# A change to a kernel

A Trainium2 kernel in raw Bass. Each change is traced through the code before it is run; then its result is given, and at the end why.

## The inputs

The reference program's inputs, by name, type and shape:

~~~text
x: float32 [3125, 128]
src: int32 [53125]
dst: int32 [53125]
edge_attr_32: float32 [53125, 32]
L0_gnn_W: float32 [128, 128]
L0_gnn_att: float32 [256]
L0_gnn_bias: float32 [128]
L1_gnn_Wq: float32 [128, 128]
L1_gnn_bq: float32 [128]
L1_gnn_Wk: float32 [128, 128]
L1_gnn_bk: float32 [128]
L1_gnn_Wv: float32 [128, 128]
L1_gnn_bv: float32 [128]
L1_gnn_We: float32 [32, 8]
L1_gnn_be: float32 [8]
L1_gnn_Wo: float32 [128, 128]
L1_gnn_bo: float32 [128]
L1_gnn_gamma: float32 [128]
L1_gnn_beta: float32 [128]
~~~

## The kernel

This version passes the check below. Parts that the changes do not touch are left out, as marked.

~~~python
from contextlib import ExitStack
import concourse.bass as bass
from concourse import mybir
F32 = mybir.dt.float32
BF16 = mybir.dt.bfloat16
I32 = mybir.dt.int32
ALU = mybir.AluOpType
ACT = mybir.ActivationFunctionType
AX = mybir.AxisListType
NODES, EDGES, F, ED, H = 3125, 53125, 128, 32, 8
DH = F // H
P = 128
BN = 125
BLOCKS = NODES // BN
TILES = -(-EDGES // P)
FULL = EDGES // P
REST = EDGES - FULL * P
GV = P // H
GROUPS = -(-(TILES + BLOCKS - 1) // GV)
VISITS = GROUPS * GV
# ... lines 21 to 25 left out
QV = 4
VP = 112
VK = VISITS // VP
GK = VP // GV
SLOT = DH + 2
W0 = F + H
W1 = 2 * F
ROW = 2 * P + 2
ATTR_C = 16
AG = -(-TILES // ATTR_C)
PAD_DST = 4000
BIG = float(2 ** 100)
LOW = -BIG
# ... lines 39 to 44 stand in the diff
def gnn_kernel(nc, x, src, dst, edge_attr, w0, att, bias0, wq, bq, wk, bk, wv, bv, we, be, wo, bo, gamma,
               beta, out):
    ctx = ExitStack()
    def sb(name, shape, dt=F32):
        return ctx.enter_context(nc.sbuf_tensor(name, shape, dt))
    def sem(name):
        return ctx.enter_context(nc.semaphore(name))
    def wait(eng, s, value):
        if not isinstance(value, int) or value > 0:
            if isinstance(s, Signal):
                eng.wait_ge(s.s, s.base + value)
            else:
                eng.wait_ge(s, value)
    with ctx:
        edge_rows = nc.dram_tensor("edge_rows", (TILES + 1, ROW), I32, kind="Internal").ap()
# ... lines 60 to 63 left out
        xs = sb("xs", [BN, BLOCKS, F])
        hn = sb("hn", [BN, BLOCKS, F])
        h0b = sb("h0b", [P, VISITS * H])
        h0 = h0b[0:BN, 0:BLOCKS * W0].rearrange("p (b f) -> p b f", f=W0)
        ebias = h0b[:, 0:VISITS * H].rearrange("p (v h) -> p v h", h=H)
        nd = sb("nd", [BN, BLOCKS, 2 * H])
        nd3 = sb("nd3", [BN, BLOCKS, 3, 2 * H], BF16)
        acc = sb("acc", [BN, BLOCKS, H * SLOT])
# ... lines 72 to 74 left out
        G = sb("G", [P, UNROLL, GV, W1])
# ... lines 76 to 79 left out
        work2 = G[0:BN, :, :, :].rearrange("p u v f -> p (u v f)")[:, BLOCKS * F:2 * BLOCKS * F].rearrange(
            "p (b f) -> p b f", f=F)
        bias_v = G[0:VP, :, :, :].rearrange("p u v f -> p (u v f)")[:, 8192:8192 + VK * P * H].rearrange(
            "p (k e h) -> p k e h", k=VK, h=H)
        rows_i = G[0:VP, :, :, :].rearrange("p u v f -> p (u v f)")[:, 0:VK * ROW].bitcast(I32).rearrange(
            "p (k r) -> p k r", k=VK)
        S = sb("S", [P, UNROLL, GV, BN])
        ST_ = sb("ST", [P, GV, P])
        ST = ST_[0:BN, :, :]
        ST_b = ST_[0:BN, :, :].rearrange("p v e -> p (v e)").bitcast(BF16)[:, 0:GV * P].rearrange("p (v e) -> p v e", v=GV)
        PV = sb("PV", [P, GV, H, SLOT])
# ... lines 91 to 95 left out
        def views(tensor, start, shapes):
            made, at = [], start
            for parts, shape, dt in shapes:
                size = 1
                for d in shape:
                    size *= d
                v = tensor[0:parts, at:at + size]
                if dt is not F32:
                    v = v.bitcast(dt)
                names = "abc"[:len(shape)]
                made.append(v.rearrange(f"p ({' '.join(names)}) -> p {' '.join(names)}", **dict(zip(names, shape)))
                            if len(shape) > 1 else v)
                at += size
# ... lines 109 to 117 stand in the diff
            (BN, (6, BLOCKS * H), F32), (VP, (VK, ROW), F32)))
        nst = nst_.rearrange("p k (b h) -> p k b h", h=H)
        pen = sb("pen", [P, GROUPS, P + 1], BF16)
        pcur = sb("pcur", [P, UNROLL, P + 1], BF16)
        idx_all = sb("idx_all", [P, VISITS + UNROLL * GV], I32)
        idx_stage = sb("idx_stage", [P, UNROLL, GV], I32)
# ... lines 124 to 144 left out
        attrT = sb("attrT", [P, QV * P])
        ident = sb("ident", [P, P])
        ones = sb("ones", [P, P])
# ... lines 148 to 156 stand in the diff
        Hsel = sb("Hsel", [P, H])
        E0 = sb("E0", [P, H])
        pad_i = sb("pad_i", [1, 2, P + 2], I32)
        FL = sb("FL", [TILES // QV, 2, QV])
        vstat = sb("vstat", [VP, 10, VK])
        tidx = sb("tidx", [VP, VK], I32)
        chain_b = sb("chain_b", [VP, 2, VK, H])
        w0n = sb("w0n", [F, F])
        attc = sb("attc", [P, 2])
        attblk = sb("attblk", [P, 2 * H])
        WA = sb("WA", [P, F + 2 * H])
        Wqkv = sb("Wqkv", [P, 3 * F])
        Wo = sb("Wo", [P, F])
        WeBD = sb("WeBD", [P, QV, H])
# ... lines 171 to 191 stand in the diff
        s_penfree = sem("pen_bank_free")
        s_idx0 = sem("first_indices")
        s_watt, s_wps, s_wc = sem("att_blocks"), sem("weights_products"), sem("weights_ready")
        s_tab = [sem("table0_out"), sem("table1_out")]
        s_ebout, s_ebin, s_ebt, s_ebe = sem("bias_rows_out"), sem("bias_rows_in"), sem("bias_transposed"), sem("bias_copied")
        s_ebfin = sem("bias_complete")
        s_out = sem("out_written")
        s_self, s_hp, s_kvb, s_hrelu, s_xbeta, s_norm, s_res = (sem(n) for n in (
# ... lines 200 to 206 stand in the diff
                         carry=GROUPS, u_done=GROUPS, hop2=GROUPS, cc_mul=GROUPS, cc_done=GROUPS, f_done=GROUPS,
                         m_done=GROUPS, dd_ready=2 * GROUPS, p_ready=GROUPS, ps_ready=GROUPS, pT=GROUPS, pcols=GROUPS,
                         pv_ready=QUARTERS, mm_done=SUMMED, acc_added=SUMMED, df=2 * GROUPS, r8_ready=GROUPS,
# ... lines 210 to 212 left out
        class Layer:
            def __init__(self, n):
                self.sem = {k: sem(f"{k}_{n}") for k in NODE_SEMS} | loop_sem
                self.base = {k: (n == 1) * v for k, v in LOOP_SEMS.items()}
            def __getitem__(self, k):
                return Signal(self.sem[k], self.base.get(k, 0))
        L = [Layer(0), Layer(1)]
# ... lines 220 to 223 left out
        NODE_SEMS = NODE_SEMS[:5]
# ... lines 225 to 245 left out
        def attr_done(q):
            return min(q + 1, AG) if isinstance(q, int) else q + 1
        def restages(g):
# ... lines 249 to 263 stand in the diff
                         dst[FULL * P - 1:EDGES].rearrange("(a c) -> a c", a=1)).then_inc(s_er, 16)
            sp.dma_start(edge_rows[0:1, P:P + 1], pad_i[0:1, 0, P:P + 1]).then_inc(s_er, 16)
            sp.dma_start(edge_rows[FULL:FULL + 1, REST:P], pad_i[0:1, 0, 0:P - REST]).then_inc(s_er, 16)
# ... lines 267 to 277 stand in the diff
                wait(sp, L[0]["feat_out"], n + 1)
                sp.dma_start(table0_v[:, b0:b0 + nb, :], h0[:, b0:b0 + nb, :]).then_inc(s_tab[0], 16)
            sp.wait_ge(s_tail, 32)
            sp.wait_ge(s_penfree, -(-GROUPS // 3))
            def step(g, u, i, new, mid, old):
                if not has_attr(g, new):
                    return
                wait(sp, a_T, g - UNROLL + 1)
                to = attr_in[:, u, :]
                for lo, hi in ((0, 112), (112, 127)):
                    sp.dma_start(to[lo:hi, :],
                                 bass.AP(tensor=edge_attr.tensor, offset=lo * TILES * ED + g * (ATTR_C * ED),
                                         ap=[[TILES * ED, hi - lo], [1, ATTR_C * ED]])).then_inc(s_attr[u], 16)
# ... lines 291 to 311 left out
        def _(pool):
            n = [0]
            Rep4 = Rep.rearrange("p r (v h) -> p r v h", h=H)
            def then(ins):
                n[0] += 1
                ins.then_inc(s_pool, 1)
                pool.wait_ge(s_pool, n[0])
            pool.memset(pad_i[0:1, 0, 0:P], 0).then_inc(s_pool, 1)
            pool.memset(pad_i[0:1, 0, P:P + 2], -1).then_inc(s_pool, 1)
            pool.memset(pad_i[0:1, 1, :], PAD_DST).then_inc(s_pool, 1)
            pool.memset(ones[:, :], 1.0).then_inc(s_pool, 1)
            n[0] = 4
            then(pool.memset(dst_nat, NODES - 1))
            pool.sem_inc(s_const, 1)
            pool.memset(ident[:, :], 0.0).then_inc(s_pool, 1)
            pool.memset(HselT[:, :, :], 0.0).then_inc(s_pool, 1)
            pool.memset(Rep, 0.0).then_inc(s_pool, 1)
            n[0] += 3
# ... lines 330 to 338 stand in the diff
                                    base=0, pattern=[[0, H]], channel_multiplier=1))
            pool.sem_inc(s_const, 1)
            then(pool.affine_select(out=HselT[:, :, :], in_=HselT[:, :, :], compare_op=ALU.not_equal, fill=1.0,
                                    base=0, pattern=[[0, GV], [-1, H]], channel_multiplier=1))
            then(pool.affine_select(out=Rep4, in_=Rep4, compare_op=ALU.not_equal, fill=1.0,
                                    base=0, pattern=[[-GV, GK], [-1, GV], [0, H]], channel_multiplier=1))
            for t, w, k in ((headmask, H, DH), (Vsel, GV, H)):
                then(pool.affine_select(out=t[:, :], in_=ones[:, 0:w], compare_op=ALU.is_ge, fill=0.0,
                                        base=0, pattern=[[-k, w]], channel_multiplier=1))
                then(pool.affine_select(out=t[:, :], in_=t[:, :], compare_op=ALU.is_ge, fill=0.0,
                                        base=k - 1, pattern=[[k, w]], channel_multiplier=-1))
            pool.sem_inc(s_const, 1)
            pool.wait_ge(s_er, 160)
            pool.wait_ge(s_tidx, 1)
# ... lines 353 to 358 stand in the diff
                    wait(pool, s["idx_staged"], g - (UNROLL - 1))
                    for j in range(new):
                        wait(pool, s["pv_ready"], 4 * (g - UNROLL) + j + 1)
                        pool.sem_inc(s_go, 1)
                        for v in range(QV * j, QV * j + QV):
                            pool.indirect_dma_start(
                                G[:, u, v, 0:w], None, table,
                                bass.IndirectOffsetOnAxis(ap=idx_stage[:, u, v:v + 1], axis=0)
# ... lines 367 to 370 left out
            gathers(0, table0, W0)
# ... lines 372 to 383 left out
            for b0, nb in CHUNKS:
                wait(pool, L[1]["kv_copied"], b0 + nb)
                pool.tensor_tensor(kv[:, b0:b0 + nb, :], kv[:, b0:b0 + nb, :],
                                   rowv[:, 2:4, :].rearrange("p k f -> p (k f)").unsqueeze(1).to_broadcast([BN, nb, 2 * F]),
                                   ALU.add).then_inc(s_kvb, 1)
            pool.wait_ge(s_tab[1], 16 * len(CHUNKS))
            pool.wait_ge(s_ebt, VK * H)
# ... lines 391 to 393 left out
            for n, (b0, nb) in enumerate(CHUNKS):
                b = slice(b0, b0 + nb)
                pool.wait_ge(s_norm, n + 1)
# ... lines 397 to 414 stand in the diff
            act.wait_ge(s_vte, 2)
            act.activation(idx_stage[:, :, :].rearrange("p u v -> p (u v)"), idx_all[:, 0:UNROLL * GV], ACT.Copy).then_inc(s_idx0, 1)
            act.wait_ge(s_vt, 3)
            for k, w in enumerate((H * SLOT, F, 3 * 2 * H)):
                act.activation(offs[k], ex[0][0:1, 0:VISITS], ACT.Copy, scale=float(w)).then_inc(s_vte, 1)
            act.wait_ge(s_vt, 4)
            for k in range(2):
                to = chain_pen[:, k, :].rearrange("p (g v) -> p g v", v=GV)
                act.activation(to[:, :, ::-1] if k else to, bank[4 + k][0:H, 0:VISITS].rearrange("p (g v) -> p g v", v=GV),
                               ACT.Copy, scale=BIG).then_inc(s_vte, 1)
            act.wait_ge(s_vt, 5)
            act.activation(first_lid[:, :], sm[0:H, 256:256 + GROUPS], ACT.Copy).then_inc(s_vte, 1)
            def deviations(s, c, source, scrap):
                wait(act, s["xc"], c + 1)
                b0, nb = CHUNKS[c]
                for b in range(b0, b0 + nb):
                    last = act.activation(scrap[:, b, :], source[:, b, :], ACT.Square, bias=st[:, 1, b:b + 1],
                                          accum_out=st[:, 2, b:b + 1])
                last.then_inc(s.sem["sq"], 1)
            def root(s, c):
                wait(act, s["var"], c + 1)
                b0, nb = CHUNKS[c]
                act.activation(st[:, 4, b0:b0 + nb], st[:, 3, b0:b0 + nb], ACT.Sqrt).then_inc(s.sem["std"], 1)
            def transposed(s, n, used, count, rectify=True):
                wait(act, s["hT_ps"], n + 1)
# ... lines 440 to 465 stand in the diff
                wait(act, s_penfree, c - 1)
                act.activation(prod[:, c % 2, 0:ng * (P + 2)], ms[c % 2][:, 0:ng * (P + 2)], ACT.Copy,
                               scale=BIG).then_inc(s_pene, 1)
            def layer(n):
                s = L[n]
                pen_f = pen[:, :, :].rearrange("p g e -> p (g e)")
                def evac(g, j):
                    wait(act, s["t_done"], 4 * g + j + 1)
                    wait(act, s["expanded"], 4 * (g - 1) + j + 1)
                    act.activation((ST if n else ST_b)[:, QV * j:QV * j + QV, :],
                                   tp[j % 2][0:BN, :].rearrange("p (v e) -> p v e", v=QV), ACT.Copy).then_inc(s.sem["st_ready"], 1)
# ... lines 477 to 540 left out
                        act.activation(kv[:, b, :], feat_bank(b)[0:BN, F:3 * F], ACT.Copy).then_inc(L[1].sem["kv_copied"], 1)
# ... lines 542 to 546 left out
            def msgs_transposed(n):
# ... lines 548 to 550 left out
                act.activation(HT[:, n % 2, 0:nb * BN], tp[n % 2][:, 0:nb * BN], ACT.Copy).then_inc(s_fTe, 1)
            msgs_transposed(0)
            msgs_transposed(1)
            for k in range(len(CHUNKS) + 1):
                if k + 2 < len(CHUNKS):
                    msgs_transposed(k + 2)
                if k < len(CHUNKS):
                    deviations(F_, k, hn, work3)
                if k:
                    root(F_, k - 1)
        @block.tensor
# ... lines 562 to 578 stand in the diff
                last = pe.transpose(tp[0][:, VP * k:VP * k + VP], rows_f[:, k, 0:P], iv)
            last.then_inc(s_vt, 1)
            pe.wait_ge(s_vlid, 1)
            for k in range(VK):
                last = pe.transpose(tp[1][:, VP * k:VP * k + VP], lid_v[:, k, :], iv)
            last.then_inc(s_vt, 1)
            for k in range(VK):
                last = pe.matmul(ex[0][0:1, VP * k:VP * k + VP], vstat[:, 5, k:k + 1], iv, start=True, stop=True)
            last.then_inc(s_vt, 1)
            for m in range(2):
                for k in range(VK):
                    last = pe.matmul(bank[4 + m][0:H, VP * k:VP * k + VP],
                                     chain_b[:, m, k, :], iv, start=True, stop=True)
# ... lines 592 to 614 stand in the diff
                wait(pe, s_pene, c - 1)
                for g in range(3 * c, min(3 * c + 3, GROUPS)):
                    last = pe.matmul(ms[c % 2][:, (g % 3) * (P + 2):(g % 3 + 1) * (P + 2)],
                                     Rep[:, g % GK, :], rows_f[:, g // GK, P:ROW],
                                     start=True, stop=True)
                last.then_inc(s_pent, 1)
            def layer(n):
# ... lines 622 to 624 left out
                def one_hot_T(g, u, j):
                    wait(pe, s["S_ready"], 4 * g + j + 1)
                    wait(pe, s["st_ready"], 4 * g + j - 1)
                    for k in range(QV):
                        last = pe.transpose(tp[j % 2][0:BN, k * P:k * P + P], S[:, u, QV * j + k, :], ident[:, :])
# ... lines 630 to 657 left out
                def step(g, u, i, new, mid, old):
# ... lines 659 to 717 left out
                    if n == 0 and has_attr(g, new):
                        pe.wait_ge(s_attr[u], 48 * (i + 1))
                        wait(pe, a_Te, g)
                        for k in range(QV):
                            last = pe.transpose(ex[1][:, k * P:k * P + P], attr_in[:, u, k * P:k * P + P], ident[:, :])
                        last.then_inc(a_T, 1)
                    if mid:
# ... lines 725 to 728 left out
                        pe.transpose(sT[:, 2 * P:3 * P], EP[:, 0, :], ident[:, :]).then_inc(s.sem["pT"], 1)
                        wait(pe, s["r8_ready"], q + 1)
                        wait(pe, s["ohf_ready"], q + 1)
                        pe.matmul(sm[0:BN, 128:128 + H], OHF[:, :], R8[:, :], start=True, stop=True).then_inc(s.sem["al_mm"], 1)
                    if 2 * old > 7:
                        sums(g, u, 7)
                    if n == 0 and has_attr(g, new):
                        wait(pe, a_Te, g + 1)
                        wait(pe, a_out, g)
                        wait(pe, s["al_ready"], g)
                        for k in range(QV):
                            last = pe.matmul(sm[:, 256 + 32 * k:256 + 32 * k + 32], attrT[:, k * P:k * P + P],
# ... lines 741 to 747 stand in the diff
            for n, (b0, nb) in enumerate(CHUNKS):
                transposes(L[1], n, b0, nb)
                wait(pe, L[1]["hT"], n + 1)
                for k in range(nb):
                    wait(pe, L[1]["feat_out"], m - FEAT_BANKS + 1)
                    pe.matmul(feat_bank(m)[0:BN, 0:3 * F], HT[:, n % 2, k * BN:k * BN + BN], Wqkv[:, :],
                              start=True, stop=True).then_inc(L[1].sem["feat_done"], 1)
                    m += 1
            wait(pe, L[1]["feat_out"], BLOCKS)
            pe.wait_ge(s_ebin, 16 * VK)
# ... lines 758 to 762 left out
            for n, (b0, nb) in enumerate(CHUNKS):
                pe.wait_ge(s_fin_on, n + 1)
                wait(pe, s_fTe, n - 1)
                for k in range(nb):
                    last = pe.transpose(tp[n % 2][:, k * BN:k * BN + BN], work2[:, b0 + k, :], ident[0:BN, 0:BN])
                last.then_inc(s_fT, 1)
                pe.wait_ge(s_fTe, n + 1)
                wait(pe, s_fh, n - 1)
                for k in range(nb):
                    last = pe.matmul(ex[n % 2][0:BN, k * F:k * F + F], HT[:, n % 2, k * BN:k * BN + BN], Wo[:, :],
                                     start=True, stop=True)
                last.then_inc(s_fo, 1)
        @block.vector
        def _(ve):
            n_v = [0]
            def then(ins):
                n_v[0] += 1
# ... lines 780 to 829 stand in the diff
                ve.tensor_scalar(st[:, 1, b], st[:, 0, b], -1.0 / F, None, op0=ALU.mult).then_inc(s.sem["xc"], 1)
            def variance(s, c):
                b = slice(CHUNKS[c][0], sum(CHUNKS[c]))
                wait(ve, s["sq"], c + 1)
                ve.tensor_scalar(st[:, 3, b], st[:, 2, b], 1.0 / F, 1e-5, op0=ALU.mult, op1=ALU.add).then_inc(s.sem["var"], 1)
            def normalise(s, c, source, to):
                b0, nb = CHUNKS[c]
                wait(ve, s["std"], c + 1)
                then(ve.reciprocal(st[:, 5, b0:b0 + nb], st[:, 4, b0:b0 + nb]))
                for b in range(b0, b0 + nb):
# ... lines 840 to 872 stand in the diff
            ve.scalar_tensor_tensor(nd[:, :, H:2 * H], nst[:, 0, :, :], SLOPE, nst[:, 0, :, :], op0=ALU.mult,
                                    op1=ALU.max).then_inc(s_v, 1)
            n_v[0] += 1
            ve.wait_ge(s_v, n_v[0])
            then(ve.tensor_copy(nd3[:, :, 0, :], nd[:, :, :]))
            then(ve.tensor_tensor(nd[:, :, :], nd[:, :, :], nd3[:, :, 0, :], ALU.subtract))
# ... lines 879 to 884 stand in the diff
                d = prod[:, c % 2, 0:ng * (P + 2)].rearrange("p (g e) -> p g e", g=ng)
                ve.tensor_tensor(pen[:, 3 * c:3 * c + ng, :], d[:, :, 0:P + 1], d[:, :, 1:P + 2], ALU.subtract).then_inc(s_penfree, 1)
            ve.wait_ge(s_penfree, -(-GROUPS // 3))
            ve.wait_ge(s_vte, 8)
            ve.wait_ge(s_bz, 16)
            then(ve.tensor_tensor(xs[:, :, :], xs[:, :, :], rowv[:, 0, :].unsqueeze(1).to_broadcast([BN, BLOCKS, F]), ALU.add))
            def layer(n):
                s = L[n]
                k = 2 - n
                acc_f = acc[:, :, :].rearrange("p b f -> p (b f)")
# ... lines 895 to 1157 left out
                        ve.tensor_tensor(q_sb[:, b, :], feat_bank(b)[0:BN, 0:F], rowv[:, 1, :], ALU.add).then_inc(L[1].sem["feat_out"], 1)
# ... lines 1159 to 1193 left out
_OUTS = [((3125, 128), 'float32')]
# ... lines 1195 to 1210 left out
    got = tuple(r.results[0][f"out_{i}_dram"] for i in range(len(_OUTS)))
    return got[0]
~~~

## The check

Each version is built for the chip and then run in the instruction-level simulator with its race detector on. The run must end, and the outputs must be finite and agree with the reference within bounds. A version can fail by a data race, a semaphore race, a deadlock, NaN or inf, wrong values, a read of memory that it has not written, or a refusal by the build. The simulator fills memory that was never written with NaN and refuses most reads of bytes that still belong to an earlier tile.

## Change 1, to the kernel above

~~~diff
--- before.py
+++ after.py
@@ -39,6 +39,9 @@
 SLOPE = 0.2
 CHUNKS = [(s, min(3, BLOCKS - s)) for s in range(0, BLOCKS, 3)]
 FEAT_BANKS = 4
+FAR = 10000.0
+ROWS_AT = 6
+X_PARTS = [(0, 1), (1, 3), (3, 6), (6, len(CHUNKS))]
 class Signal:
     def __init__(self, s, base):
         self.s, self.base = s, base
@@ -109,9 +112,9 @@
             return made
         S_flat = S[:, :, :, :].rearrange("p k v n -> p (k v n)")
         work3 = S_flat[0:BN, 0:BLOCKS * F].rearrange("p (b f) -> p b f", f=F)
-        dst_nat, ge, vend, vtmp, lid_v, FLB_, cmpb, iota_i = views(S_flat, 0, (
-            (TILES // QV, (QV * P,), I32), (BLOCKS - 1, (2, TILES), F32), (VP, (TILES,), F32), (VP, (2, TILES), F32),
-            (VP, (VK, P), F32), (TILES // QV, (2 * QV, BLOCKS - 1), F32), (VP, (VK, BLOCKS - 1), F32), (P, (P,), I32)))
+        dst_nat, before_, below, cuts, lid_v, cmpb, iota_i = views(S_flat, 0, (
+            (TILES // QV, (QV * P,), I32), (TILES // QV, (2 * (BLOCKS - 1), QV), F32), (TILES // QV, (2, BLOCKS - 1), F32),
+            (VP, (7, BLOCKS - 1), F32), (VP, (VK, P), F32), (VP, (3 * VK, BLOCKS - 1), F32), (P, (P,), I32)))
         HT, Rep = views(ST_[:, :, :].rearrange("p v e -> p (v e)"), 0, (
             (P, (2, 3 * BN), F32), (VP, (GK, GV * H), F32)))
         nst_, rows_f = views(PV[:, :, :, :].rearrange("p v h k -> p (v h k)"), 0, (
@@ -148,9 +151,8 @@
         iota_n = sb("iota_n", [P, P])
         thr_row = sb("thr_row", [P, BLOCKS - 1])
         thr_i = sb("thr_i", [P, BLOCKS - 1], I32)
-        thr_col = sb("thr_col", [P, 1])
         vcol = sb("vcol", [VP, VK])
-        vcol_i = sb("vcol_i", [VP, VK + 1], I32)
+        vcol_i = sb("vcol_i", [VP, VK], I32)
         headmask = sb("headmask", [P, H])
         Vsel = sb("Vsel", [P, GV])
         HselT = sb("HselT", [H, GV, H])
@@ -171,21 +173,25 @@
         rowv = sb("rowv", [BN, 7, F])
         be_r = sb("be_r", [P, H])
         st = sb("st", [BN, 6, BLOCKS])
+        halves = sb("halves", [BN, BLOCKS, 6])
+        mv = sb("mv", [BN, BLOCKS, 2])
+        eps = sb("eps", [BN, 2])
         bank = [ctx.enter_context(nc.psum_tensor(f"bank{i}", [P, 512], F32)) for i in range(8)]
         tp = bank[0:2]
         ex = bank[2:4]
         ms = bank[4:6]
         sT = bank[6]
         sm = bank[7]
-        s_dst, s_x, s_w, s_pad, s_er, s_bz = (sem(n) for n in (
-            "dst_in", "x_in", "weights_in", "pads_out", "edge_rows_out", "bias_pad_out"))
+        s_dst, s_w0, s_w, s_er, s_bz, s_acc0, s_eps = (sem(n) for n in (
+            "dst_in", "first_weights_in", "weights_in", "edge_rows_out", "bias_pad_out", "sums_cleared", "eps_set"))
+        s_x = [sem(f"x_in{k}") for k in range(len(X_PARTS))]
         s_tail = sem("attr_tail_out")
         s_attr = [sem(f"attr_in{k}") for k in range(UNROLL)]
         s_rows = sem("rows_in")
         s_const = sem("constants")
         s_pool = sem("pool_done")
         s_v = sem("vector_done")
-        s_fl, s_flT, s_ge, s_diff = sem("firsts_lasts"), sem("firsts_lasts_rows"), sem("block_steps"), sem("steps_summed")
+        s_fl, s_cuts = sem("tiles_below"), sem("tiles_below_summed")
         s_tidx, s_rowsf, s_vlid = sem("tile_index"), sem("rows_as_float"), sem("visit_ids")
         s_vt, s_vte = sem("visit_transposes"), sem("visit_copies")
         s_pent, s_pene = sem("pen_spread"), sem("pen_copied")
@@ -200,7 +206,8 @@
             "loop_sums", "loop_messages", "keys_values_complete", "h_rectified", "x_plus_beta",
             "normalised", "result"))
         s_go = sem("quarters_gathered")
-        NODE_SEMS = ("xc", "sq", "var", "std", "hn", "hT_ps", "hT", "feat", "feat_out", "feat_done", "kv_copied")
+        NODE_SEMS = ("xc", "sq", "var", "std", "hn", "hT_ps", "hT", "feat", "feat_out", "feat_done", "kv_copied",
+                     "halves", "inverse", "scales")
         LOOP_SEMS = dict(S_ready=QUARTERS, t_done=QUARTERS, st_ready=QUARTERS, expanded=QUARTERS, qk_done=0,
                          score_parts=GROUPS, scores_ready=GROUPS, es_ready=GROUPS, scoreT=GROUPS, esT_ready=GROUPS,
                          smax_ready=GROUPS, edge_scans=2 * GROUPS, rh_ready=GROUPS, hop1=GROUPS, x_done=GROUPS,
@@ -249,15 +256,20 @@
             return not (isinstance(g, int) and g + UNROLL >= GROUPS)
         @block.sync
         def _(sp):
+            x_v = x.rearrange("(b p) f -> p b f", p=BN)
+            def load_x(k):
+                b0, b1 = CHUNKS[X_PARTS[k][0]][0], sum(CHUNKS[X_PARTS[k][1] - 1])
+                sp.dma_start(xs[:, b0:b1, :], x_v[:, b0:b1, :]).then_inc(s_x[k], 16)
+            load_x(0)
+            load_x(1)
             sp.wait_ge(s_const, 1)
             a = 96 * QV * P
             sp.dma_start(dst_nat[0:96, :], dst[0:a].rearrange("(p c) -> p c", p=96)).then_inc(s_dst, 16)
             b = 103 * QV * P
             sp.dma_start(dst_nat[96:103, :], dst[a:b].rearrange("(p c) -> p c", c=QV * P)).then_inc(s_dst, 16)
             sp.dma_start(dst_nat[103:104, 0:EDGES - b], dst[b:EDGES].rearrange("(a c) -> a c", a=1)).then_inc(s_dst, 16)
-            sp.dma_start(edge_rows[0:FULL, 0:P], src[0:FULL * P].rearrange("(t c) -> t c", c=P)).then_inc(s_er, 16)
-            sp.dma_start(edge_rows[1:FULL, P:ROW],
-                         bass.AP(tensor=dst.tensor, offset=P - 1, ap=[[P, FULL - 1], [1, P + 2]])).then_inc(s_er, 16)
+            load_x(2)
+            load_x(3)
             sp.dma_start(edge_rows[0:1, P + 1:ROW], dst[0:P + 1].rearrange("(a c) -> a c", a=1)).then_inc(s_er, 16)
             sp.dma_start(edge_rows[FULL:FULL + 1, 0:REST], src[FULL * P:EDGES].rearrange("(a c) -> a c", a=1)).then_inc(s_er, 16)
             sp.dma_start(edge_rows[FULL:FULL + 1, P:P + 1 + REST],
@@ -267,11 +279,19 @@
             sp.dma_start(edge_rows[FULL + 1:FULL + 2, 0:P], pad_i[0:1, 0, 0:P]).then_inc(s_er, 16)
             sp.dma_start(edge_rows[FULL:FULL + 1, P + 1 + REST:ROW], pad_i[0:1, 1, 0:P + 1 - REST]).then_inc(s_er, 16)
             sp.dma_start(edge_rows[FULL + 1:FULL + 2, P:ROW], pad_i[0:1, 1, :]).then_inc(s_er, 16)
-            sp.dma_start(xs[:, :, :], x.rearrange("(b p) f -> p b f", p=BN)).then_inc(s_x, 16)
+            for k, w in enumerate((wq, wk, wv)):
+                sp.dma_start(Wqkv[:, F * k:F * k + F], w).then_inc(s_w, 16)
+            sp.dma_start(Wo[:, :], wo).then_inc(s_w, 16)
+            sp.wait_ge(s_v, 1)
+            for c in range(QV):
+                sp.dma_start(WeBD[ED * c:ED * c + ED, c, :], we).then_inc(s_w, 16)
+            for k, b in enumerate((bias0, bq, bk, bv, bo, gamma, beta)):
+                sp.dma_start(rowv[:, k, :], b.rearrange("(a f) -> a f", a=1).to_broadcast([BN, F])).then_inc(s_w, 16)
+            sp.dma_start(be_r[:, :], be.rearrange("(a f) -> a f", a=1).to_broadcast([P, H])).then_inc(s_w, 16)
             m = EDGES - 127 * TILES
             sp.dma_start(attr_tail[0:m, :], edge_attr[127 * TILES:EDGES, :]).then_inc(s_tail, 16)
             sp.dma_start(attr_tail[m:AG * ATTR_C, :], ones[0:AG * ATTR_C - m, 0:ED]).then_inc(s_tail, 16)
-            sp.wait_ge(s_v, 5)
+            sp.wait_ge(s_acc0, 1)
             sp.dma_start(bias_rows[TILES:TILES + 1, :], acc[0:1, :, :].rearrange("p b f -> p (b f)")[:, 0:P * H]).then_inc(s_bz, 16)
             table0_v = table0.rearrange("(b p) f -> p b f", p=BN)
             for n, (b0, nb) in enumerate(CHUNKS):
@@ -330,9 +350,8 @@
             then(pool.memset(E0[:, :], 0.0))
             pool.iota(iota_i[:, :], pattern=[[1, P]], base=0, channel_multiplier=0).then_inc(s_pool, 1)
             pool.iota(thr_i[:, :], pattern=[[BN, BLOCKS - 1]], base=BN, channel_multiplier=0).then_inc(s_pool, 1)
-            pool.iota(vcol_i[:, 0:VK], pattern=[[VP, VK]], base=0, channel_multiplier=1).then_inc(s_pool, 1)
-            pool.iota(vcol_i[:, VK:VK + 1], pattern=[[0, 1]], base=BN, channel_multiplier=BN).then_inc(s_pool, 1)
-            n[0] += 4
+            pool.iota(vcol_i[:, :], pattern=[[VP, VK]], base=0, channel_multiplier=1).then_inc(s_pool, 1)
+            n[0] += 3
             then(pool.affine_select(out=ident[:, :], in_=ident[:, :], compare_op=ALU.not_equal, fill=1.0,
                                     base=0, pattern=[[-1, P]], channel_multiplier=1))
             then(pool.affine_select(out=E0[:, :], in_=E0[:, :], compare_op=ALU.not_equal, fill=1.0,
@@ -353,6 +372,7 @@
             for k in range(VK):
                 pool.indirect_dma_start(rows_i[:, k, :], None, edge_rows,
                                         bass.IndirectOffsetOnAxis(ap=tidx[:, k:k + 1], axis=0)).then_inc(s_rows, 16)
+            pool.memset(acc[:, :, :], 0.0).then_inc(s_acc0, 1)
             def gathers(n, table, w):
                 s = L[n]
                 def step(g, u, i, new, mid, old):
@@ -397,18 +417,40 @@
                 pool.tensor_tensor(work[:, b, :], work[:, b, :], xs[:, b, :], ALU.add).then_inc(s_res, 1)
         @block.scalar
         def _(act):
-            act.dma_start(w0n[:, :], w0).then_inc(s_w, 16)
+            act.dma_start(w0n[:, :], w0).then_inc(s_w0, 16)
             for k in range(2):
-                act.dma_start(attc[:, k:k + 1], att.rearrange("(t p a) -> t p a", p=P, a=1)[k]).then_inc(s_w, 16)
-            for k, w in enumerate((wq, wk, wv)):
-                act.dma_start(Wqkv[:, F * k:F * k + F], w).then_inc(s_w, 16)
-            act.dma_start(Wo[:, :], wo).then_inc(s_w, 16)
-            act.wait_ge(s_v, 5)
-            for c in range(QV):
-                act.dma_start(WeBD[ED * c:ED * c + ED, c, :], we).then_inc(s_w, 16)
-            for k, b in enumerate((bias0, bq, bk, bv, bo, gamma, beta)):
-                act.dma_start(rowv[:, k, :], b.rearrange("(a f) -> a f", a=1).to_broadcast([BN, F])).then_inc(s_w, 16)
-            act.dma_start(be_r[:, :], be.rearrange("(a f) -> a f", a=1).to_broadcast([P, H])).then_inc(s_w, 16)
+                act.dma_start(attc[:, k:k + 1], att.rearrange("(t p a) -> t p a", p=P, a=1)[k]).then_inc(s_w0, 16)
+            act.dma_start(edge_rows[0:FULL, 0:P], src[0:FULL * P].rearrange("(t c) -> t c", c=P)).then_inc(s_er, 16)
+            act.dma_start(edge_rows[1:FULL, P:ROW],
+                          bass.AP(tensor=dst.tensor, offset=P - 1, ap=[[P, FULL - 1], [1, P + 2]])).then_inc(s_er, 16)
+            act.wait_ge(s_eps, 1)
+            act.activation(eps[:, 1:2], eps[:, 0:1], ACT.Sqrt)
+            act.wait_ge(s_wps, 2)
+            act.activation(WA[:, 0:F], sm[:, 0:F], ACT.Copy).then_inc(s_wc, 1)
+            act.activation(WA[:, F:F + 2 * H], sm[:, F:F + 2 * H], ACT.Copy).then_inc(s_wc, 1)
+            def spread(c):
+                wait(act, L[0]["xc"], c + 1)
+                b0, nb = CHUNKS[c]
+                act.activation(st[:, 4, b0:b0 + nb], mv[:, b0:b0 + nb, 1], ACT.Sqrt, bias=eps[:, 0:1]).then_inc(L[0].sem["std"], 1)
+            def rectified(c):
+                wait(act, L[0]["scales"], c + 1)
+                b0, nb = CHUNKS[c]
+                for b in range(b0, b0 + nb):
+                    last = act.activation(hn[:, b, :], xs[:, b, :], ACT.Relu, bias=st[:, 1, b:b + 1], scale=st[:, 5, b:b + 1])
+                last.then_inc(L[0].sem["hn"], 1)
+            def features0(n):
+                b0, nb = CHUNKS[n]
+                wait(act, L[0]["feat"], n + 1)
+                got = ex[n % 2][0:BN, 0:nb * (F + 2 * H)].rearrange("p (b f) -> p b f", b=nb)
+                act.activation(h0[:, b0:b0 + nb, :], got[:, :, 0:W0], ACT.Copy).then_inc(L[0].sem["feat_out"], 1)
+                act.activation(nd[:, b0:b0 + nb, 0:H], got[:, :, W0:W0 + H], ACT.Copy).then_inc(L[0].sem["feat_done"], 1)
+            for k in range(len(CHUNKS) + 3):
+                if k < len(CHUNKS):
+                    spread(k)
+                if 0 <= k - 1 < len(CHUNKS):
+                    rectified(k - 1)
+                if 0 <= k - 3:
+                    features0(k - 3)
             act.wait_ge(s_vt, 2)
             act.activation(idx_all[:, 0:VISITS], tp[0][:, 0:VISITS], ACT.Copy).then_inc(s_vte, 1)
             act.activation(lid[:, :], tp[1][:, 0:VISITS], ACT.Copy).then_inc(s_vte, 1)
@@ -440,26 +482,6 @@
                 wait(act, used, count)
                 nb = CHUNKS[n][1]
                 act.activation(HT[:, n % 2, 0:nb * BN], tp[n % 2][:, 0:nb * BN], ACT.Relu if rectify else ACT.Copy).then_inc(s.sem["hT"], 1)
-            def features0(n):
-                b0, nb = CHUNKS[n]
-                if n == 0:
-                    wait(act, s_wc, 2)
-                wait(act, L[0]["feat"], n + 1)
-                got = ex[n % 2][0:BN, 0:nb * (F + 2 * H)].rearrange("p (b f) -> p b f", b=nb)
-                act.activation(h0[:, b0:b0 + nb, :], got[:, :, 0:W0], ACT.Copy).then_inc(L[0].sem["feat_out"], 1)
-                act.activation(nd[:, b0:b0 + nb, 0:H], got[:, :, W0:W0 + H], ACT.Copy).then_inc(L[0].sem["feat_done"], 1)
-            act.wait_ge(s_wps, 2)
-            act.activation(WA[:, 0:F], sm[:, 0:F], ACT.Copy).then_inc(s_wc, 1)
-            act.activation(WA[:, F:F + 2 * H], sm[:, F:F + 2 * H], ACT.Copy).then_inc(s_wc, 1)
-            for k in range(len(CHUNKS) + 3):
-                if k < len(CHUNKS):
-                    deviations(L[0], k, xs, work2)
-                if 0 <= k - 1 < len(CHUNKS):
-                    root(L[0], k - 1)
-                if 0 <= k - 2 < len(CHUNKS):
-                    transposed(L[0], k - 2, L[0]["feat"], k - 3)
-                if 0 <= k - 3:
-                    features0(k - 3)
             for c in range(-(-GROUPS // 3)):
                 ng = min(3, GROUPS - 3 * c)
                 act.wait_ge(s_pent, c + 1)
@@ -562,17 +584,34 @@
         def _(pe):
             regs = [pe.alloc_register(f"pe_off{k}") for k in range(GV)]
             t4 = TILES // QV
-            pe.wait_ge(s_const, 2)
             pe.wait_ge(s_fl, 1)
-            for w in range(2):
-                for k in range(QV):
-                    last = pe.matmul(bank[w][0:BLOCKS - 1, k:TILES:QV], FLB_[:, w * QV + k, :], ident[0:t4, 0:t4], start=True, stop=True)
-            last.then_inc(s_flT, 1)
-            pe.wait_ge(s_ge, 1)
-            pe.matmul(bank[2][0:VP, 0:TILES], ones[0:BLOCKS - 1, 0:VP], ge[:, 1, :], start=True, stop=True).then_inc(s_diff, 1)
+            pe.matmul(bank[2][0:VP, 0:2 * (BLOCKS - 1)], ones[0:t4, 0:VP], below[:, :, :].rearrange("p w b -> p (w b)"),
+                      start=True, stop=True).then_inc(s_cuts, 1)
             pe.wait_ge(s_watt, 1)
             pe.transpose(sm[:, 0:F], w0n[:, :], ident[:, :]).then_inc(s_wps, 1)
             pe.matmul(sm[:, F:F + 2 * H], w0n[:, :], attblk[:, :], start=True, stop=True).then_inc(s_wps, 1)
+            def transposes(s, n, b0, nb):
+                wait(pe, s["hn"], n + 1)
+                wait(pe, s["hT"], n - 1)
+                for k in range(nb):
+                    last = pe.transpose(tp[n % 2][:, k * BN:k * BN + BN], hn[:, b0 + k, :], ident[0:BN, 0:BN])
+                last.then_inc(s.sem["hT_ps"], 1)
+            wait(pe, s_wc, 2)
+            def features(n):
+                wait(pe, L[0]["hT"], n + 1)
+                wait(pe, L[0]["feat_out"], n - 1)
+                wait(pe, L[0]["feat_done"], n - 1)
+                for k in range(CHUNKS[n][1]):
+                    last = pe.matmul(ex[n % 2][0:BN, k * (F + 2 * H):(k + 1) * (F + 2 * H)], HT[:, n % 2, k * BN:k * BN + BN],
+                                     WA[:, :], start=True, stop=True)
+                last.then_inc(L[0].sem["feat"], 1)
+            for n, (b0, nb) in enumerate(CHUNKS):
+                transposes(L[0], n, b0, nb)
+                if n:
+                    features(n - 1)
+            features(len(CHUNKS) - 1)
+            wait(pe, L[0]["feat_done"], len(CHUNKS))
+            wait(pe, L[0]["hT"], len(CHUNKS))
             pe.wait_ge(s_rowsf, 1)
             iv = ident[0:VP, 0:VP]
             for k in range(VK):
@@ -592,23 +631,6 @@
             last.then_inc(s_vt, 1)
             pe.wait_ge(s_vte, 2)
             pe.matmul(sm[0:H, 256:256 + GROUPS], E0[:, :], lid[:, 0:VISITS:GV], start=True, stop=True).then_inc(s_vt, 1)
-            def transposes(s, n, b0, nb):
-                wait(pe, s["hn"], n + 1)
-                wait(pe, s["hT"], n - 1)
-                for k in range(nb):
-                    last = pe.transpose(tp[n % 2][:, k * BN:k * BN + BN], hn[:, b0 + k, :], ident[0:BN, 0:BN])
-                last.then_inc(s.sem["hT_ps"], 1)
-            pe.wait_ge(s_vte, 5)
-            wait(pe, s_wc, 2)
-            for n, (b0, nb) in enumerate(CHUNKS):
-                transposes(L[0], n, b0, nb)
-                wait(pe, L[0]["hT"], n + 1)
-                wait(pe, L[0]["feat_out"], n - 1)
-                wait(pe, L[0]["feat_done"], n - 1)
-                for k in range(nb):
-                    last = pe.matmul(ex[n % 2][0:BN, k * (F + 2 * H):(k + 1) * (F + 2 * H)], HT[:, n % 2, k * BN:k * BN + BN],
-                                     WA[:, :], start=True, stop=True)
-                last.then_inc(L[0].sem["feat"], 1)
             pe.wait_ge(s_const, 3)
             pe.wait_ge(s_vte, 7)
             for c in range(-(-GROUPS // 3)):
@@ -741,7 +763,7 @@
                                              WeBD[:, :, :].rearrange("p c h -> p (c h)"), start=True, stop=True)
                         last.then_inc(a_mm, 1)
                 run_groups(pe, step)
-            pe.wait_ge(s_w, 19 * 16)
+            pe.wait_ge(s_w, 16 * 16)
             wait(pe, L[0]["feat_done"], len(CHUNKS) + 1)
             layer(0)
             m = 0
@@ -780,50 +802,116 @@
                 ins.then_inc(s_v, 1)
                 ve.wait_ge(s_v, n_v[0])
             regs = [ve.alloc_register(f"ve_off{k}") for k in range(GV)]
-            then(ve.memset(WeBD[:, :, :], 0.0))
+            ve.memset(WeBD[:, :, :], 0.0).then_inc(s_v, 1)
             ve.memset(idx_all[:, VISITS:], 0).then_inc(s_v, 1)
             ve.memset(D[:, :, :, :], LOW).then_inc(s_v, 1)
-            ve.memset(PV[:, :, :, :], 0.0).then_inc(s_v, 1)
             n_v[0] += 3
-            then(ve.memset(acc[:, :, :], 0.0))
+            ve.memset(eps[:, :], 1e-5).then_inc(s_eps, 1)
+            nb_ = BLOCKS - 1
+            t4 = TILES // QV
             ve.wait_ge(s_const, 2)
-            ve.tensor_copy(iota_n[:, :], iota_i[:, :]).then_inc(s_v, 1)
             ve.tensor_copy(thr_row[:, :], thr_i[:, :]).then_inc(s_v, 1)
-            ve.tensor_copy(vcol[:, :], vcol_i[:, 0:VK]).then_inc(s_v, 1)
-            n_v[0] += 3
-            then(ve.tensor_copy(thr_col[0:BLOCKS - 1, :], vcol_i[0:BLOCKS - 1, VK:VK + 1]))
+            n_v[0] += 1
+            then(ve.tensor_copy(vcol[:, :], vcol_i[:, :]))
             ve.wait_ge(s_dst, 48)
             then(ve.tensor_copy(FL[:, :, :], dst_nat[:, :].rearrange("p (k c) -> p c k", k=QV)[:, ::P - 1, :]))
-            t4 = TILES // QV
-            ve.tensor_copy(FLB_,
-                           FL[:, :, :].rearrange("p w k -> p (w k)").unsqueeze(2).to_broadcast([t4, 2 * QV, BLOCKS - 1])
-                           ).then_inc(s_fl, 1)
-            ve.wait_ge(s_flT, 1)
-            then(ve.tensor_scalar(ge[:, 0, :], bank[1][0:BLOCKS - 1, 0:TILES], thr_col[0:BLOCKS - 1, :], None, op0=ALU.is_ge))
-            ve.scalar_tensor_tensor(ge[:, 1, :], bank[0][0:BLOCKS - 1, 0:TILES], thr_col[0:BLOCKS - 1, :], ge[:, 0, :],
-                                    op0=ALU.is_lt, op1=ALU.mult).then_inc(s_ge, 1)
-            ve.memset(vtmp[:, 0, :], 1.0).then_inc(s_v, 1)
-            n_v[0] += 1
+            then(ve.tensor_tensor(before_.rearrange("p (w b) k -> p w b k", w=2),
+                                  FL[:, :, :].unsqueeze(2).to_broadcast([t4, 2, nb_, QV]),
+                                  thr_row[0:t4, :].unsqueeze(1).unsqueeze(3).to_broadcast([t4, 2, nb_, QV]), ALU.is_lt))
+            ve.tensor_reduce(below.rearrange("p w b -> p (w b)"), before_, AX.X, ALU.add).then_inc(s_fl, 1)
+            ve.tensor_scalar(vstat[:, 0, :], vcol[:, :], FAR, None, op0=ALU.subtract).then_inc(s_v, 1)
+            ve.memset(cuts[:, 6, :], 0.0).then_inc(s_v, 1)
+            ve.tensor_copy(iota_n[:, :], iota_i[:, :]).then_inc(s_v, 1)
+            n_v[0] += 3
             ve.wait_ge(s_v, n_v[0])
-            ve.wait_ge(s_diff, 1)
-            then(ve.tensor_tensor_scan(vend[:, :], vtmp[:, 0, :], bank[2][0:VP, 0:TILES], 0.0, ALU.add, ALU.add))
-            for k in range(VK):
-                then(ve.scalar_tensor_tensor(vtmp[:, 1, :], vend[:, :], vcol[:, k:k + 1], vend[:, :], op0=ALU.is_le, op1=ALU.mult))
-                ve.tensor_reduce(vstat[:, 1, k:k + 1], vtmp[:, 1, :], AX.X, ALU.max).then_inc(s_v, 1)
-                n_v[0] += 1
-                then(ve.tensor_scalar(vtmp[:, 0, :], vend[:, :], vcol[:, k:k + 1], None, op0=ALU.is_le))
-                then(ve.tensor_reduce(vstat[:, 0, k:k + 1], vtmp[:, 0, :], AX.X, ALU.add))
-            ve.tensor_copy(tidx[:, :], vstat[:, 0, :]).then_inc(s_tidx, 1)
-            ve.wait_ge(s_w, 19 * 16)
+            first_in, last_in, inside, rank, visit, tile = (cuts[:, k, :] for k in range(6))
+            ve.wait_ge(s_cuts, 1)
+            then(ve.tensor_copy(cuts[:, 0:2, :].rearrange("p w b -> p (w b)"), bank[2][0:VP, 0:2 * nb_]))
+            then(ve.tensor_tensor(inside, first_in, last_in, ALU.subtract))
+            then(ve.tensor_tensor_scan(rank, cuts[:, 6, :], inside, 0.0, ALU.add, ALU.add))
+            then(ve.scalar_tensor_tensor(tile, inside, -FAR, last_in, op0=ALU.mult, op1=ALU.add))
+            then(ve.tensor_tensor(visit, tile, rank, ALU.add))
+            def visits_by_cut(to, limit, cut, op):
+                then(ve.tensor_tensor(cmpb[:, VK * to:VK * to + VK, :], cut.unsqueeze(1).to_broadcast([VP, VK, nb_]),
+                                      limit.unsqueeze(2).to_broadcast([VP, VK, nb_]), op))
+            visits_by_cut(0, vstat[:, 0, :], visit, ALU.is_le)
+            then(ve.tensor_reduce(vstat[:, 1, :], cmpb[:, 0:VK, :], AX.X, ALU.add))
+            then(ve.tensor_tensor(vstat[:, 2, :], vcol[:, :], vstat[:, 1, :], ALU.subtract))
+            ve.tensor_scalar(tidx[:, :], vstat[:, 2, :], float(TILES), None, op0=ALU.min).then_inc(s_tidx, 1)
+            ve.wait_ge(s_w0, 48)
             ve.wait_ge(s_const, 3)
             for k in range(2):
                 ve.tensor_scalar(attblk[:, k * H:k * H + H], headmask[:, :], attc[:, k:k + 1], None, op0=ALU.mult).then_inc(s_v, 1)
             n_v[0] += 2
             ve.wait_ge(s_v, n_v[0])
             ve.sem_inc(s_watt, 1)
-            then(ve.tensor_reduce(Hsel[:, :], ident[:, :].rearrange("p (v h) -> p h v", h=H), AX.X, ALU.add))
-            then(ve.tensor_scalar(Wqkv[:, 0:F], Wqkv[:, 0:F], DH ** -0.5, None, op0=ALU.mult))
-            then(ve.tensor_scalar(rowv[:, 1, :], rowv[:, 1, :], DH ** -0.5, None, op0=ALU.mult))
+            def halves_of(c):
+                for k, (c0, c1) in enumerate(X_PARTS):
+                    if c == c0:
+                        ve.wait_ge(s_x[k], 16)
+                b0, nb = CHUNKS[c]
+                for b in range(b0, b0 + nb):
+                    last = ve.bn_stats(halves[:, b, :], xs[:, b, :])
+                last.then_inc(L[0].sem["halves"], 1)
+            def moments(c):
+                wait(ve, L[0]["halves"], c + 1)
+                b0, nb = CHUNKS[c]
+                for b in range(b0, b0 + nb):
+                    last = ve.bn_aggr(mv[:, b, :], halves[:, b, :])
+                last.then_inc(L[0].sem["xc"], 1)
+            def inverses(c):
+                wait(ve, L[0]["std"], c + 1)
+                b0, nb = CHUNKS[c]
+                ve.reciprocal(st[:, 5, b0:b0 + nb], st[:, 4, b0:b0 + nb]).then_inc(L[0].sem["inverse"], 1)
+            def shifts(c):
+                wait(ve, L[0]["inverse"], c + 1)
+                b0, nb = CHUNKS[c]
+                ve.scalar_tensor_tensor(st[:, 1, b0:b0 + nb], mv[:, b0:b0 + nb, 0], -1.0, st[:, 5, b0:b0 + nb],
+                                        op0=ALU.mult, op1=ALU.mult).then_inc(L[0].sem["scales"], 1)
+            def transposed0(n):
+                wait(ve, L[0]["hT_ps"], n + 1)
+                wait(ve, L[0]["feat"], n - 1)
+                nb = CHUNKS[n][1]
+                ve.tensor_copy(HT[:, n % 2, 0:nb * BN], tp[n % 2][:, 0:nb * BN]).then_inc(L[0].sem["hT"], 1)
+            def visit_blocks():
+                then(ve.tensor_scalar(vstat[:, 3, :], vstat[:, 2, :], float(TILES), None, op0=ALU.min))
+                then(ve.tensor_scalar(vstat[:, 4, :], vstat[:, 3, :], FAR, None, op0=ALU.subtract))
+                visits_by_cut(1, vstat[:, 3, :], first_in, ALU.is_le)
+                visits_by_cut(2, vstat[:, 4, :], tile, ALU.is_lt)
+                ve.tensor_reduce(vstat[:, 5, :], cmpb[:, VK:2 * VK, :], AX.X, ALU.add).then_inc(s_v, 1)
+                n_v[0] += 1
+                then(ve.tensor_reduce(vstat[:, 6, :], cmpb[:, 2 * VK:3 * VK, :], AX.X, ALU.add))
+                then(ve.tensor_tensor(vstat[:, 1, :], vstat[:, 1, :], vstat[:, 5, :], ALU.add))
+                then(ve.tensor_tensor(vstat[:, 1, :], vstat[:, 1, :], vstat[:, 6, :], ALU.subtract))
+                then(ve.tensor_scalar(vstat[:, 5, :], vstat[:, 1, :], float(BLOCKS - 1), None, op0=ALU.min))
+                then(ve.tensor_scalar(vstat[:, 6, :], vstat[:, 5, :], float(BN), None, op0=ALU.mult))
+            def visit_rows():
+                ve.wait_ge(s_rows, 16 * VK)
+                ve.tensor_copy(rows_f[:, :, :], rows_i[:, :, :]).then_inc(s_rowsf, 1)
+                ve.wait_ge(s_rowsf, 1)
+                ve.tensor_tensor(vstat[:, 7, :], rows_f[:, :, P], rows_f[:, :, 2 * P], ALU.subtract).then_inc(s_v, 1)
+                ve.tensor_tensor(vstat[:, 8, :], rows_f[:, :, P + 1], rows_f[:, :, 2 * P + 1], ALU.subtract).then_inc(s_v, 1)
+                n_v[0] += 2
+                then(ve.tensor_tensor(lid_v[:, :, :], rows_f[:, :, P + 1:2 * P + 1],
+                                      vstat[:, 6, :].unsqueeze(2).to_broadcast([VP, VK, P]), ALU.subtract))
+                then(ve.tensor_copy(chain_b[:, :, :, :].rearrange("p m k h -> p (m k) h"),
+                                    vstat[:, 7:9, :].rearrange("p m k -> p (m k)").unsqueeze(2).to_broadcast([VP, 2 * VK, H])))
+                ve.sem_inc(s_vlid, 1)
+            for k in range(len(CHUNKS) + 2):
+                if k < len(CHUNKS):
+                    halves_of(k)
+                if 0 <= k - 1 < len(CHUNKS):
+                    inverses(k - 1)
+                if k < len(CHUNKS):
+                    moments(k)
+                if 0 <= k - 1 < len(CHUNKS):
+                    shifts(k - 1)
+                if 0 <= k - 2:
+                    transposed0(k - 2)
+                if k == 2:
+                    visit_blocks()
+                if k == ROWS_AT:
+                    visit_rows()
             def sums_of(s, c, source):
                 b = slice(CHUNKS[c][0], sum(CHUNKS[c]))
                 then(ve.tensor_reduce(st[:, 0, b], source[:, b, :], AX.X, ALU.add))
@@ -840,33 +928,6 @@
                     last = ve.tensor_scalar(to[:, b, :], source[:, b, :], st[:, 1, b:b + 1], st[:, 5, b:b + 1],
                                             op0=ALU.add, op1=ALU.mult)
                 last.then_inc(s.sem["hn"], 1)
-            ve.wait_ge(s_rows, 16 * VK)
-            ve.tensor_copy(rows_f[:, :, :], rows_i[:, :, :]).then_inc(s_rowsf, 1)
-            ve.wait_ge(s_rowsf, 1)
-            then(ve.tensor_tensor(cmpb[:, :, :], rows_f[:, :, P + 1:P + 2].to_broadcast([VP, VK, BLOCKS - 1]),
-                                  thr_row[0:VP, :].unsqueeze(1).to_broadcast([VP, VK, BLOCKS - 1]), ALU.is_ge))
-            then(ve.tensor_reduce(vstat[:, 2, :], cmpb[:, :, :], AX.X, ALU.add))
-            then(ve.tensor_tensor(vstat[:, 3, :], vcol[:, :], vstat[:, 1, :], ALU.subtract))
-            then(ve.tensor_tensor(vstat[:, 4, :], vstat[:, 3, :], vstat[:, 2, :], ALU.add))
-            then(ve.tensor_scalar(vstat[:, 5, :], vstat[:, 4, :], float(BLOCKS - 1), None, op0=ALU.min))
-            then(ve.tensor_scalar(vstat[:, 6, :], vstat[:, 5, :], float(BN), None, op0=ALU.mult))
-            then(ve.tensor_tensor(vstat[:, 7, :], rows_f[:, :, P], rows_f[:, :, 2 * P], ALU.subtract))
-            then(ve.tensor_tensor(vstat[:, 8, :], rows_f[:, :, P + 1], rows_f[:, :, 2 * P + 1], ALU.subtract))
-            ve.tensor_copy(chain_b[:, :, :, :].rearrange("p m k h -> p (m k) h"),
-                           vstat[:, 7:9, :].rearrange("p m k -> p (m k)").unsqueeze(2).to_broadcast([VP, 2 * VK, H])
-                           ).then_inc(s_v, 1)
-            n_v[0] += 1
-            then(ve.tensor_tensor(lid_v[:, :, :], rows_f[:, :, P + 1:2 * P + 1],
-                                  vstat[:, 6, :].unsqueeze(2).to_broadcast([VP, VK, P]), ALU.subtract))
-            ve.sem_inc(s_vlid, 1)
-            ve.wait_ge(s_x, 16)
-            for k in range(len(CHUNKS) + 2):
-                if k < len(CHUNKS):
-                    sums_of(L[0], k, xs)
-                if 0 <= k - 1 < len(CHUNKS):
-                    variance(L[0], k - 1)
-                if 0 <= k - 2:
-                    normalise(L[0], k - 2, xs, hn)
             wait(ve, L[0]["feat_out"], len(CHUNKS))
             wait(ve, L[0]["feat_done"], len(CHUNKS))
             then(ve.tensor_tensor(nst[:, 0, :, :], h0[:, :, F:W0], nd[:, :, 0:H], ALU.add))
@@ -879,6 +940,11 @@
             then(ve.tensor_copy(nd3[:, :, 1, :], nd[:, :, :]))
             then(ve.tensor_tensor(nd[:, :, :], nd[:, :, :], nd3[:, :, 1, :], ALU.subtract))
             ve.tensor_copy(nd3[:, :, 2, :], nd[:, :, :]).then_inc(L[0].sem["feat_done"], 1)
+            ve.wait_ge(s_w, 16 * 16)
+            ve.tensor_reduce(Hsel[:, :], ident[:, :].rearrange("p (v h) -> p h v", h=H), AX.X, ALU.add).then_inc(s_v, 1)
+            ve.tensor_scalar(Wqkv[:, 0:F], Wqkv[:, 0:F], DH ** -0.5, None, op0=ALU.mult).then_inc(s_v, 1)
+            n_v[0] += 2
+            then(ve.tensor_scalar(rowv[:, 1, :], rowv[:, 1, :], DH ** -0.5, None, op0=ALU.mult))
             for c in range(-(-GROUPS // 3)):
                 ng = min(3, GROUPS - 3 * c)
                 ve.wait_ge(s_pene, c + 1)
~~~

### Trace

1. Hunks in order.
- New constants `FAR`, `ROWS_AT = 6`, `X_PARTS`.
- `S_flat` views recut: `before_`, `below`, `cuts`, a larger `cmpb`.
- `thr_col` dropped, `vcol_i` narrowed.
- New `halves`, `mv`, `eps`; new semaphores `s_w0`, `s_acc0`, `s_eps`, four `s_x`, `s_cuts`.
- `NODE_SEMS` gains three names.
- SP: `x` loaded in four parts, two `edge_rows` DMAs leave, weight DMAs arrive, `bias_rows` waits on `s_acc0`.
- Pool: one iota fewer; `acc` memset added.
- ACT: `w0n`/`attc` on `s_w0`, two `edge_rows` DMAs, layer-0 normalisation moved ahead of the visit copies.
- PE: `s_const` wait removed, one matmul into `bank[2]`, feature loop moved earlier, `s_w` count 256.
- DVE: `PV` and `acc` memsets removed, new visit arithmetic, `bn_stats`/`bn_aggr` pipeline, `HT` copies, weight scaling moved late.

2. Numbers. BLOCKS 25, TILES 416, FULL 415, GV 16, GROUPS 28, VISITS 448, VK 4, nine CHUNKS, t4 104. View offsets in `S_flat`: `dst_nat` 0–512, `before_` 512–704, `below` 704–752, `cuts` 752–920, `lid_v` 920–1432, `cmpb` 1432–1720, `iota_i` 1720–1848. They are disjoint and smaller than before. New SBUF is about 0.8 KiB per partition.

3. DMA counts. `s_w`: 3+1+4+7+1 = 16 DMAs, 256, matching both waits. `s_w0`: 3 DMAs, 48. `s_er`: SP keeps 8, ACT issues 2, total 160. `s_dst` stays 48. Each `s_x[k]` has one DMA; the parts cover blocks 0–3, 3–9, 9–18, 18–25, and `halves_of` waits at c = 0, 1, 3, 6. `s_vte`: 2+3+2+1 = 8, unchanged.

4. Does the `s_v` bookkeeping still identify instructions? Three memsets increment it, `n_v` becomes 3. SP's `wait_ge(s_v, 1)` is met by the `WeBD` memset, the first instruction on the Vector queue, which the Trainium skill's page "PSUM — Partial Sum Buffer" states is a strict FIFO. The old code used `then` on this memset, the new code does not, but every increment still comes from that one engine and is attached to an engine instruction. Later: +1 and `then` give 5, `FL` 6, `before_` 7, +3 gives 10. The counts agree.

5. The removed `pe.wait_ge(s_const, 2)`. The first matmul reads `ones` and `below` after `s_fl`. DVE passed `ve.wait_ge(s_const, 2)` before raising `s_fl`, and Pool waited on `s_pool` for the `ones` memset before its first `s_const` increment. The `ident` read follows `s_watt`, raised after `ve.wait_ge(s_const, 3)`. Both are closed through DVE.

6. PSUM `bank[2]` is `ex[0]`. DVE reads it after `s_cuts`, in a `then` copy. `features(0)` rewrites it after `hT >= 1`, which DVE raises later. `ex[n % 2]` reuse waits on `feat_out` and `feat_done` of n−1. `tp[n % 2]` reuse waits `hT >= n-1`. `HT` slot reuse: `transposed0(n)` waits `feat >= n-1`, meaning `features(n-2)` finished. The visit transposes and the `ex[0][0:1]` matmuls follow `feat_done >= 9` and `hT >= 9`. `sm` is read by ACT after `s_wps >= 2`, and PE waits `s_wc >= 2` before going on.

7. Deadlock by hand. DVE k=1: `inverses(0)` needs `spread(0)`, which needs `moments(0)`, done at k=0. Before `spread(0)` ACT also needs `s_wps`, which needs `s_watt`, raised before the DVE loop. DVE k=2: `transposed0(0)` needs `transposes(0)`, hence `rectified(0)` (ACT k=1, after `spread(1)`, which needs `moments(1)`). DVE k=4: `transposed0(2)` needs `feat >= 1`; PE order T0, T1, F0, T2 delivers it. F2 comes after T3 and needs `features0(0)`, ACT k=3, after `rectified(2)` and `shifts(2)` at DVE k=3. Last trips: ACT k=11 needs `feat >= 9`, needing `hT >= 9` from DVE k=10. `visit_rows` needs `s_rows`, from Pool after `s_er` and `s_tidx`, none behind DVE k=6. SP stops at `s_acc0` only after its `s_er` and `s_w` DMAs are issued. No cycle.

8. Same-engine hazards on DVE. `halves`→`moments` waits on `halves`; `inverses`→`shifts` waits on `inverse`. `visit_blocks` reads `vstat[:, 2]` after its `then`; `visit_rows` reads `vstat[:, 6]` after its `then`, and `chain_b` follows a wait covering both unwaited writes. `eps[:, 0:1]` is read after `s_eps`; `eps[:, 1:2]` is written and never read. DVE's late `ident` read sits behind `s_const >= 3`.

9. `NODE_SEMS = NODE_SEMS[:5]` runs after `L` is built, so the three new names exist in `L[0]`.

10. Values. `first_in[b]` counts tiles whose first `dst` lies below boundary b, `last_in` those whose last does; `inside` is 1 for a straddling tile. The scan with a zero first operand and ADD, ADD gives the inclusive rank; the old scan with ones and ADD, ADD used the same form. Example: tile 16 straddles boundary 0, so `visit = 17 - FAR`. Visit 16: count 0, tile 16; `first_in = 17 <= 16` false; block 0. Visit 17: count 1, tile 16, block 1. Visit 18: tile 17; 1 + 1 − (16 < 17) = 1. Correct. A non-straddling boundary has `visit` without −FAR, never counted, and enters through `first_in <= tile`. All magnitudes are exact in fp32. `rectified` computes relu(x·inv − mean·inv), equal to the old normalise followed by Relu at the transpose copy. How `bn_stats` lays out its six values the Trainium skill does not say.

11. The `acc` memset on Pool. SP's read follows `s_acc0`. DVE's first use of `acc` is in layer 0, behind `s_bz >= 16`, which completes after that read. The memset follows the `rows_i` DMAs on the queue but touches other bytes.

12. The removed `ve.memset(PV[:, :, :, :], 0.0)`. Who writes `PV` before its first read? `PV` holds 16·8·18 = 2304 words per partition. `nst_` covers words 0–1200 on partitions 0–125, `rows_f` covers 1200–2232 on partitions 0–112. At least partitions 125–127, and words 2232–2304 everywhere, are now unwritten until the layer loop. The old memset ran before `nst[:, 0]` and `rows_f` were written, so zero content could not have been relied on in the bytes they fill; it could only have served initialisation of the remaining bytes. With `SLOT = DH + 2`, the loop plausibly fills 16 values and one or two extra columns per head; if one of the 18 is padding that the summing matmul still streams, it would read unwritten bytes on partitions 125–127. The lines that write and read `PV` in the loop are left out, so this stays open and cannot decide the verdict.

13. `work2`, no longer written by layer-0 `deviations`, was scrap there; `st` rows 0, 2, 3 are rewritten by later stages before use.

14. Weighing. Printed lines show consistent counts, ordered PSUM reuse, no cycle and correct indices. The riskiest printed new access is `features(0)` overwriting `bank[2]` after the cut counts, closed by `wait(pe, L[0]["hT"], n + 1)` behind the `then` copy. The open risk is an unwritten read of `PV` in omitted lines, then a refusal of the new statistics instructions. The forecast is a pass, with moderate confidence.

Verdict before the run: it passes the check (chance of passing: 56 in 100).

### Result

The version passed the check. It also gave the right result on a Trainium2 chip.

## Why change 1 passed

A near version failed with a data race:

~~~text
RaceCondition: Single-core race (core 0)
READ(vstat) without proper synchronization with prior op WRITE(vstat) which is DVE instruction #51, but this READ is only synchronized with DVE instructions through #50.
Prior Instruction I-9506 : DVE TensorReduce wait:S[vector_done]>=24 out=[dt.float32@vstat_set+20:[[40, 112], [1, 4]]] in=[dt.float32@S_set+1528:[[6000, 112], [24, 4], [1, 24]]] op=AluOpType.add axis=AxisListType.X  update:S[vector_done]++1
Current Instruction I-9508 : DVE TensorTensor out=[dt.float32@vstat_set+4:[[40, 112], [1, 4]]] in=[dt.float32@vstat_set+4:[[40, 112], [1, 4]], dt.float32@vstat_set+20:[[40, 112], [1, 4]]] op=AluOpType.add  update:S[vector_done]++1
~~~

From that version to this one:

~~~diff
--- before.py
+++ after.py
@@ -880,6 +880,6 @@
                 visits_by_cut(2, vstat[:, 4, :], tile, ALU.is_lt)
                 ve.tensor_reduce(vstat[:, 5, :], cmpb[:, VK:2 * VK, :], AX.X, ALU.add).then_inc(s_v, 1)
-                ve.tensor_reduce(vstat[:, 6, :], cmpb[:, 2 * VK:3 * VK, :], AX.X, ALU.add).then_inc(s_v, 1)
-                n_v[0] += 2
+                n_v[0] += 1
+                then(ve.tensor_reduce(vstat[:, 6, :], cmpb[:, 2 * VK:3 * VK, :], AX.X, ALU.add))
                 then(ve.tensor_tensor(vstat[:, 1, :], vstat[:, 1, :], vstat[:, 5, :], ALU.add))
                 then(ve.tensor_tensor(vstat[:, 1, :], vstat[:, 1, :], vstat[:, 6, :], ALU.subtract))
~~~

The weakest place is `visit_blocks`, where VectorE reads what VectorE has just written. The reduce into `vstat[:, 5, :]` only increments `s_v`, and `vstat[:, 1, :] + vstat[:, 5, :]` follows two instructions later. The line between them, `then(ve.tensor_reduce(vstat[:, 6, :], ...))`, keeps it right. Counting `n_v` from the memsets, the second `visits_by_cut` there leaves 24, the two reduces make 25 and 26, and `then` waits for 26. That covers both reduces.

The near version replaces that `then` with a bare increment and `n_v[0] += 2`, so the add issues with no wait. The message names the pair. I-9506 waits `vector_done>=24` and writes `vstat_set+20`, row 5 at `VK` = 4 words a row, from `S_set+1528`, which is `cmpb` at 1432 plus 96. I-9508 reads `vstat_set+20` and carries no wait.

The deciding rule comes from the message: a read must be synchronized with the earlier write, on the same engine too. The Trainium skill's page "VectorE: DVE Perf Modes" agrees that such a read can be stale, but states that one intervening DVE op removed the stale read in its measurements. The near version has such an op, the second reduce, so message and page disagree here. No chip run of the near version is shown: not run.

The trace in hindsight. Step 8 came nearest to the deciding place but skipped it: it checked `vstat[:, 2]`, `vstat[:, 6]` and `chain_b`, not the unwaited reduce into `vstat[:, 5, :]`. Step 14 therefore ranked `bank[2]` as riskiest. Step 4 stopped counting `s_v` at 10. Step 12's list of unwritten `PV` bytes omits partitions 112–124 of words 1200–2231, and words 200–1199 on partitions 0–124, since of `nst` only `nst[:, 0]` is written before the layer loop.

Steps 11 and 12 rested on left-out lines; step 10 left the `bn_stats` layout open. The pass settles those doubts for the check: no unwritten `PV` read was reported, and the build accepted `bn_stats` and `bn_aggr`. The chip run confirms the values.

To carry over. When a raw Bass change replaces `then(...)` by a bare `.then_inc(s_v, 1)` with a hand-kept `n_v` count, find the first reader of each such write on the same engine. Confirm that a wait reaching that write's count stands before the reader.
